# Conv matmul schedule on the tensor engine: the 252 matmuls of an image spread evenly over all 32 units, with derived tile hand-over points

A Trainium2 kernel in raw Bass, reviewed for correctness before it was run.

## The reference

~~~python
import numpy as np
import jax
import jax.numpy as jnp
def _softmax(x, axis=-1):
    return jax.nn.softmax(x, axis=axis)
def _gelu(x):
    return jax.nn.gelu(x, approximate=True)
def _silu(x):
    return jax.nn.silu(x)
def _sigmoid(x):
    return jax.nn.sigmoid(x)
def _layernorm(x, axis=-1, eps=1e-05):
    m = jnp.mean(x, axis=axis, keepdims=True)
    v = jnp.var(x, axis=axis, keepdims=True)
    return (x - m) / jnp.sqrt(v + eps)
def _scatter_add(tgt, idx, src, axis=0):
    return tgt.at[idx].add(src)
def _segment_sum(src, seg, n):
    return jax.ops.segment_sum(src, seg, n)
kernel_name = 'mk_conv_preact_d2_conv_nhwc256_r2_d50e73'
def setup_inputs(seed: int=0):
    np.random.seed(seed)
    _w = jnp.asarray
    def _rec_inputs():
        import jax
        import jax.numpy as jnp
        _gk = jax.random.key(seed)
        x = -8.268e-05 + 0.9999 * jax.random.normal(jax.random.fold_in(_gk, 1), (32, 56, 56, 128), jnp.float32)
        return x
    x = _rec_inputs()
    def _L0_conv_setup():
        import jax, jax.numpy as jnp
        import numpy as np
        WIN = (7, 7)
        SHIFT = (3, 3)
        HEADS = 8
        def _rel_pos_index(wh, ww):
            ch, cw = np.meshgrid(np.arange(wh), np.arange(ww), indexing='ij')
            coords = np.stack([ch, cw]).reshape(2, -1)
            rel = (coords[:, :, None] - coords[:, None, :]).transpose(1, 2, 0)
            rel[:, :, 0] += wh - 1
            rel[:, :, 1] += ww - 1
            rel[:, :, 0] *= 2 * ww - 1
            return rel.sum(-1)
        def _attn_mask(pad_H, pad_W, ws, ss):
            m = np.zeros((pad_H, pad_W))
            h_slices = ((0, -ws[0]), (-ws[0], -ss[0]), (-ss[0], None))
            w_slices = ((0, -ws[1]), (-ws[1], -ss[1]), (-ss[1], None))
            cnt = 0
            for h in h_slices:
                for w in w_slices:
                    m[h[0]:h[1], w[0]:w[1]] = cnt
                    cnt += 1
            m = m.reshape(pad_H // ws[0], ws[0], pad_W // ws[1], ws[1])
            m = m.transpose(0, 2, 1, 3).reshape(-1, ws[0] * ws[1])
            diff = m[:, None, :] - m[:, :, None]
            return np.where(diff != 0, -100.0, 0.0).astype(np.float32)
        key = jax.random.key(seed)
        ks = jax.random.split(key, 6)
        B, H, W, C = (32, 56, 56, 128)
        return {'x': jax.random.normal(ks[0], (B, H, W, C), jnp.float32), 'qkv_weight': jax.random.normal(ks[1], (3 * C, C), jnp.float32) * 0.02, 'qkv_bias': jax.random.normal(ks[2], (3 * C,), jnp.float32) * 0.02, 'proj_weight': jax.random.normal(ks[3], (C, C), jnp.float32) * 0.02, 'proj_bias': jax.random.normal(ks[4], (C,), jnp.float32) * 0.02, 'rel_pos_table': jax.random.normal(ks[5], ((2 * WIN[0] - 1) * (2 * WIN[1] - 1), HEADS), jnp.float32) * 0.02}
    _L0_conv_all = _L0_conv_setup()
    _L0_conv_in = {k: v for k, v in _L0_conv_all.items() if k in ('qkv_weight', 'qkv_bias', 'proj_weight', 'proj_bias', 'rel_pos_table')}
    del _L0_conv_all
    def _L1_conv_setup():
        import jax, jax.numpy as jnp
        import numpy as np
        K_SIZE = 3
        CH_IN = 128
        NFILT = 128
        def _magnitude_aware_weight(w):
            scale = jax.lax.stop_gradient(jnp.mean(jnp.abs(w), axis=(0, 1, 2), keepdims=True))
            bw_no_grad = scale * jnp.sign(w)
            clipped = jnp.clip(w, -1.0, 1.0)
            return jax.lax.stop_gradient(bw_no_grad) - jax.lax.stop_gradient(clipped) + clipped
        key = jax.random.key(seed)
        k1, k2 = jax.random.split(key)
        x = jax.random.normal(k1, (32, 56, 56, CH_IN), dtype=jnp.float32)
        stdv = 1.0 / np.sqrt(K_SIZE * K_SIZE * CH_IN)
        w = jax.random.normal(k2, (K_SIZE, K_SIZE, CH_IN, NFILT), dtype=jnp.float32) * stdv
        pruning_mask = jnp.ones((K_SIZE * K_SIZE * CH_IN, NFILT), dtype=jnp.float32)
        return {'x': x, 'w': w, 'pruning_mask': pruning_mask}
    _L1_conv_all = _L1_conv_setup()
    _L1_conv_in = {k: v for k, v in _L1_conv_all.items() if k in ('w', 'pruning_mask')}
    del _L1_conv_all
    return {'x': x, 'L0_conv_qkv_weight': _L0_conv_in['qkv_weight'], 'L0_conv_qkv_bias': _L0_conv_in['qkv_bias'], 'L0_conv_proj_weight': _L0_conv_in['proj_weight'], 'L0_conv_proj_bias': _L0_conv_in['proj_bias'], 'L0_conv_rel_pos_table': _L0_conv_in['rel_pos_table'], 'L1_conv_w': _L1_conv_in['w'], 'L1_conv_pruning_mask': _L1_conv_in['pruning_mask']}
def reference(x, L0_conv_qkv_weight, L0_conv_qkv_bias, L0_conv_proj_weight, L0_conv_proj_bias, L0_conv_rel_pos_table, L1_conv_w, L1_conv_pruning_mask):
    import jax
    import jax.numpy as jnp
    def _L0_conv_ref(x, qkv_weight, qkv_bias, proj_weight, proj_bias, rel_pos_table):
        import jax, jax.numpy as jnp
        import numpy as np
        WIN = (7, 7)
        SHIFT = (3, 3)
        HEADS = 8
        def _rel_pos_index(wh, ww):
            ch, cw = np.meshgrid(np.arange(wh), np.arange(ww), indexing='ij')
            coords = np.stack([ch, cw]).reshape(2, -1)
            rel = (coords[:, :, None] - coords[:, None, :]).transpose(1, 2, 0)
            rel[:, :, 0] += wh - 1
            rel[:, :, 1] += ww - 1
            rel[:, :, 0] *= 2 * ww - 1
            return rel.sum(-1)
        def _attn_mask(pad_H, pad_W, ws, ss):
            m = np.zeros((pad_H, pad_W))
            h_slices = ((0, -ws[0]), (-ws[0], -ss[0]), (-ss[0], None))
            w_slices = ((0, -ws[1]), (-ws[1], -ss[1]), (-ss[1], None))
            cnt = 0
            for h in h_slices:
                for w in w_slices:
                    m[h[0]:h[1], w[0]:w[1]] = cnt
                    cnt += 1
            m = m.reshape(pad_H // ws[0], ws[0], pad_W // ws[1], ws[1])
            m = m.transpose(0, 2, 1, 3).reshape(-1, ws[0] * ws[1])
            diff = m[:, None, :] - m[:, :, None]
            return np.where(diff != 0, -100.0, 0.0).astype(np.float32)
        B, H, W, C = x.shape
        ws, ss = (list(WIN), list(SHIFT))
        for i in range(2):
            if (H, W)[i] <= ws[i]:
                ws[i] = (H, W)[i]
                ss[i] = 0
        hd = C // HEADS
        pad_b = (ws[0] - H % ws[0]) % ws[0]
        pad_r = (ws[1] - W % ws[1]) % ws[1]
        x = jnp.pad(x, ((0, 0), (0, pad_b), (0, pad_r), (0, 0)))
        pad_H, pad_W = (H + pad_b, W + pad_r)
        shifted = ss[0] + ss[1] > 0
        if shifted:
            x = jnp.roll(x, (-ss[0], -ss[1]), axis=(1, 2))
        nWh, nWw = (pad_H // ws[0], pad_W // ws[1])
        nW, N = (nWh * nWw, ws[0] * ws[1])
        x = x.reshape(B, nWh, ws[0], nWw, ws[1], C).transpose(0, 1, 3, 2, 4, 5).reshape(B * nW, N, C)
        qkv = x @ qkv_weight.T + qkv_bias
        qkv = qkv.reshape(B * nW, N, 3, HEADS, hd).transpose(2, 0, 3, 1, 4)
        q, k, v = (qkv[0], qkv[1], qkv[2])
        q = q * hd ** (-0.5)
        attn = jnp.einsum('whnd,whmd->whnm', q, k)
        rpb = rel_pos_table[np.asarray(_rel_pos_index(ws[0], ws[1]))]
        attn = attn + jnp.transpose(rpb, (2, 0, 1))[None]
        if shifted:
            mask = jnp.asarray(_attn_mask(pad_H, pad_W, ws, ss))
            attn = attn.reshape(B, nW, HEADS, N, N) + mask[None, :, None]
            attn = attn.reshape(B * nW, HEADS, N, N)
        attn = jax.nn.softmax(attn, axis=-1)
        x = jnp.einsum('whnm,whmd->whnd', attn, v).transpose(0, 2, 1, 3).reshape(B * nW, N, C)
        x = x @ proj_weight.T + proj_bias
        x = x.reshape(B, nWh, nWw, ws[0], ws[1], C).transpose(0, 1, 3, 2, 4, 5).reshape(B, pad_H, pad_W, C)
        if shifted:
            x = jnp.roll(x, (ss[0], ss[1]), axis=(1, 2))
        return x[:, :H, :W, :]
    def _L1_conv_ref(x, w, pruning_mask):
        import jax, jax.numpy as jnp
        import numpy as np
        K_SIZE = 3
        CH_IN = 128
        NFILT = 128
        def _magnitude_aware_weight(w):
            scale = jax.lax.stop_gradient(jnp.mean(jnp.abs(w), axis=(0, 1, 2), keepdims=True))
            bw_no_grad = scale * jnp.sign(w)
            clipped = jnp.clip(w, -1.0, 1.0)
            return jax.lax.stop_gradient(bw_no_grad) - jax.lax.stop_gradient(clipped) + clipped
        kernel = _magnitude_aware_weight(w) * pruning_mask.reshape(K_SIZE, K_SIZE, CH_IN, NFILT)
        out = jax.lax.conv_general_dilated(x, kernel, window_strides=(1, 1), padding='SAME', dimension_numbers=('NHWC', 'HWIO', 'NHWC'))
        return out
    def _gn(v, G=32, eps=1e-05):
        B_, H_, W_, C_ = v.shape
        g = v.reshape(B_, H_, W_, G, C_ // G)
        m = jnp.mean(g, axis=(1, 2, 4), keepdims=True)
        s = jnp.var(g, axis=(1, 2, 4), keepdims=True)
        return ((g - m) / jnp.sqrt(s + eps)).reshape(v.shape)
    def _ln_c(v, eps=1e-06):
        m = jnp.mean(v, axis=-1, keepdims=True)
        s = jnp.var(v, axis=-1, keepdims=True)
        return (v - m) / jnp.sqrt(s + eps)
    def _ln_t(v, eps=1e-05):
        m = jnp.mean(v, axis=-1, keepdims=True)
        s = jnp.var(v, axis=-1, keepdims=True)
        return (v - m) / jnp.sqrt(s + eps)
    def _to_tokens(v):
        B_, H_, W_, C_ = v.shape
        return v.reshape(B_, H_ * W_, C_)
    def _from_tokens(t, like):
        return t.reshape(like.shape)
    x = x + _L0_conv_ref(_gn(x), L0_conv_qkv_weight, L0_conv_qkv_bias, L0_conv_proj_weight, L0_conv_proj_bias, L0_conv_rel_pos_table)
    x = x + _L1_conv_ref(_gn(x), L1_conv_w, L1_conv_pruning_mask)
    return x
_drawn_inputs = setup_inputs
def setup_inputs(seed=0):
    import zlib
    import numpy as np
    out = dict(_drawn_inputs(seed))
    spreads = {}
    factors = {'L0_conv_qkv_weight': 6.827,
     'L0_conv_qkv_bias': 8.0,
     'L0_conv_proj_weight': 6.132,
     'L0_conv_proj_bias': 3.231,
     'L0_conv_rel_pos_table': 8.0}
    for name, (base, spread) in spreads.items():
        noise = np.random.default_rng([zlib.crc32(name.encode()), seed]).standard_normal(out[name].shape)
        drawn = base * np.exp(spread * noise) if base else spread * noise
        out[name] = jnp.asarray(drawn.astype(out[name].dtype))
    for name, factor in factors.items():
        out[name] = (out[name] * factor).astype(out[name].dtype)
    return out
~~~

## The kernel before

This version passed the check below.

Parts that the change does not touch are left out, as marked.

~~~python
from contextlib import ExitStack
from itertools import product
import concourse.bass as bass
from concourse import mybir
ALU = mybir.AluOpType
ACT = mybir.ActivationFunctionType
AX = mybir.AxisListType
F32 = mybir.dt.float32
F16 = mybir.dt.float16
I32 = mybir.dt.int32
RMAX = bass.bass_isa.ReduceOp.max
IMGS, H, W, C = 32, 56, 56, 128
WIN, SHIFT, HEADS = 7, 3, 8
N = WIN * WIN
HD = C // HEADS
ROWS = H // WIN
NWIN = W // WIN
WP = NWIN // 2
PAIRS = HEADS // 2
UNITS = ROWS * PAIRS
ODD = 64
QP = ODD + N
RT = WIN * W
PT_SLOTS = 6
OUT_SLOTS = 2
SUM_COLS = 2 * N
SUM_PARTS = NWIN // 2
TAPS = 9
PLANES, KW = 4, 3
TILE_ROWS = 8
TILES = H // TILE_ROWS
TP = TILE_ROWS * W
TPAIRS = TILE_ROWS // 2
PP = TPAIRS * W
SUB = 4
SP_ = TP // SUB
PAD = W + 2
EPS = 1e-5
TINY = 1e-30
RSQRT_SEED = 0x5F3759DF
NEWTON = 3
WRAP = W - SHIFT
LAG_T = 2
VALUES_AT, NORMED_AT = 5, 8
MID, END = 0, 1
PROJ_AT = 9
G2_JOBS = ((6, END), (7, MID))
NORM2_AT = 9
VHI_AT, VLO_AT = 10, 12
TIN_JOBS = ((10, END), (12, END), (14, MID), (14, END), (15, MID), (17, MID), (18, END))
G1_JOBS = ((21, MID), (22, END))
NORM1_AT, HI_AT, LO_AT = 23, 24, 26
CONV_AT, CONV_STEPS = 12, 4
TOUT_LAG = 0
PLANE_ORDER = (1, 0, 2, 3)
CONV_PARTS = ((0, 2, 4), (3, 4, 5), (2, 2, 2), (6, 6, 0))
STEADY = 2
def live(i, shift=0):
    return not isinstance(i, int) or 0 <= i + shift < IMGS
def need(eng, sem, value):
    if not isinstance(value, int) or value > 0:
        eng.wait_ge(sem, value)
def misc_jobs(i):
    jobs = []
    for r in range(ROWS):
        turn, u = divmod(PROJ_AT + PAIRS * r, UNITS)
        if live(i, -turn):
            jobs.append(((u, END), "proj", r))
    for k in range(TILES):
        turn, u = tile_turned(k)
        if live(i, -1 - turn):
            jobs.append(((u, END), "tout", k))
    for shift, kind, places in ((-1, "gn2", G2_JOBS), (1, "tin", TIN_JOBS), (1, "gn1", G1_JOBS)):
        if live(i, shift):
            jobs.extend((place, kind, n) for n, place in enumerate(places))
    return sorted(jobs)
def tile_done(k):
    return divmod(CONV_AT + CONV_STEPS * (k + 1) - 1, UNITS)
def tile_turned(k):
    return divmod(CONV_AT + CONV_STEPS * (k + 1) + TOUT_LAG, UNITS)
def half_done(k):
    return divmod(CONV_AT + CONV_STEPS * (k + 1) - 2, UNITS)
def misc_number(i, kind, index):
    if isinstance(i, int):
        before, order = sum(len(misc_jobs(j)) for j in range(-1, i)), misc_jobs(i)
    else:
        order = misc_jobs(STEADY)
        before = i * len(order) + (sum(len(misc_jobs(j)) for j in range(-1, STEADY)) - STEADY * len(order))
    return before + [job[1:] for job in order].index((kind, index))
def misc_at(i, u, places=(MID, END)):
    return [job[1:] for job in misc_jobs(i if isinstance(i, int) else STEADY) if job[0][0] == u and job[0][1] in places]
def row_of(i, u, first):
    r, rest = divmod(u - first, PAIRS)
    turn, r = divmod(r, ROWS)
    return (i + turn) * ROWS + r if rest == 0 and live(i, turn) else None
def roll_pieces(rows, row0=0):
    cut = min(max(WRAP - row0, 0), rows)
    for a, b in ((0, cut), (cut, rows)):
        for c, d in ((0, WRAP), (WRAP, W)):
            if b > a:
                yield slice(a, b), slice(c, d), (row0 + a + SHIFT) % H, (c + SHIFT) % W
def build_block(nc, x, wqkv, bqkv, wproj, bproj, table, wconv, prune, ident_d, group_d, parity_d, mask_d, out):
    with ExitStack() as ctx:
        def sb(name, shape, dt=F32):
            return ctx.enter_context(nc.sbuf_tensor(name, shape, dt))
        def pb(name, shape):
            return ctx.enter_context(nc.psum_tensor(name, shape, F32))
        def sem(name):
            return ctx.enter_context(nc.semaphore(name))
        scores_ps = pb("scores_ps", [128, 2, 512])
        probsT_ps = pb("probsT_ps", [128, 512])
        attn_ps = pb("attn_ps", [128, 512])
        conv_ps = pb("conv_ps", [128, PLANES, 256])
        qkv_ps = pb("qkv_ps", [128, 512])
        misc_ps = pb("misc_ps", [128, 512])
        ident = sb("ident", [128, 128])
        group = sb("group", [128, 128])
        parity = sb("parity", [128, 2])
        three_halves, zero = sb("three_halves", [128, 1]), sb("zero", [128, 1])
        b_in = sb("b_in", [128, 4])
        wT_hi = sb("wT_hi", [128, 3, C], F16)
        wT_lo = sb("wT_lo", [128, 3, C], F16)
        w_proj = sb("w_proj", [128, C])
        head_ones = sb("head_ones", [128, SUM_PARTS, 2 * HD])
        w_max = sb("w_max", [128, 4])
        w_inv = sb("w_inv", [128, 4])
        bv2 = sb("bv2", [128, 2])
        q_scale, q_bias = sb("q_scale", [128, 1]), sb("q_bias", [128, 1])
        k_scale, k_bias = sb("k_scale", [128, 2]), sb("k_bias", [128, 2])
        out_bias = sb("out_bias", [128, 1])
        scaled_bias = sb("scaled_bias", [128, 1])
        bias = sb("bias", [128, 2, PAIRS, WP, 2, N])
        wc_hi = sb("wc_hi", [128, PLANES * KW, C], F16)
        wc_lo = sb("wc_lo", [128, PLANES * KW, C], F16)
        wc_scale = sb("wc_scale", [128, 1])
        x_in = sb("x_in", [SP_, TILES * SUB, C])
        x_of = [sb(f"x_{n}", [128, H, W]) for n in range(3)]
        result = sb("result", [128, TP])
        x_n = sb("x_n", [128, H + 2, W])
        tok_hi = sb("tok_hi", [128, ROWS * NWIN, ODD], F16)
        tok_lo = sb("tok_lo", [128, ROWS * NWIN, ODD], F16)
        plane = sb("plane", [128, 2, PLANES, TPAIRS, W])
        plane_hi = sb("plane_hi", [128, PLANES, H // 2, PAD], F16)
        plane_lo = sb("plane_lo", [128, PLANES, H // 2, PAD], F16)
        m_1, m_sum, m_diff = sb("m_1", [128, PP]), sb("m_sum", [128, PP]), sb("m_diff", [128, PP])
        conv_y = sb("conv_y", [128, TPAIRS, 2, W])
        x_out = sb("x_out", [SP_, OUT_SLOTS * SUB, C])
        q = sb("q", [128, 2, NWIN, N])
        k = sb("k", [128, 2, NWIN, 2, N])
        v = sb("v", [128, 2, NWIN, PAIRS, 2 * HD])
        s_sb = sb("s_sb", [128, 4, WP, 2, N])
        s_max = sb("s_max", [128, 4, 2 * WP])
        probs = sb("probs", [128, 2, WP, 2, ODD])
        probsT = sb("probsT", [128, PT_SLOTS, NWIN, N])
        recip = sb("recip", [128, SUM_COLS])
        recip_wide = sb("recip_wide", [128, RT])
        o_sb = sb("o_sb", [128, WIN, W])
        class Norm:
            def __init__(self, name, chunks, uses):
                self.uses = uses
                self.stats = sb(f"{name}_stats", [128, chunks, 6])
                self.mv = sb(f"{name}_mv", [128, 2])
                self.mean = sb(f"{name}_mean", [128, 1])
                self.dev = sb(f"{name}_dev", [128, 1])
                self.var = sb(f"{name}_var", [128, 2])
                self.ve = sb(f"{name}_ve", [128, 1])
                self.half = sb(f"{name}_half", [128, 1])
                self.y = sb(f"{name}_y", [128, 1])
                self.t = sb(f"{name}_t", [128, 1])
                self.shift = sb(f"{name}_shift", [128, 1])
                self.stat = sem(f"{name}_stat")
                self.mv_raw = sem(f"{name}_mv_raw")
                self.mv_ready = sem(f"{name}_mv_ready")
                self.var_ready = sem(f"{name}_var_ready")
                self.ready = sem(f"{name}_ready")
                self.ready_steps = sem(f"{name}_steps")
                self.newton = sem(f"{name}_newton")
                self.applied = sem(f"{name}_applied")
        gn1, gn2 = Norm("gn1", TILES, ROWS), Norm("gn2", ROWS + 1, TILES)
        gn1.kept_out, gn2.kept_out = zero, out_bias
        const_in = sem("const_in")
        setup_v = sem("setup_v")
        rel_zeroed = sem("rel_zeroed")
        tap_sums, channel_max = sem("tap_sums"), sem("channel_max")
        qkv_scaled, proj_turned, proj_scaled = sem("qkv_scaled"), sem("proj_turned"), sem("proj_scaled")
        setup_pe = sem("setup_pe")
        setup_pool, zeroed = sem("setup_pool"), sem("zeroed")
# ... lines 188 to 217 left out
        def flat(t):
            return t[:].rearrange("p a b -> p (a b)")
        wc_raw = flat(x_of[1])[:, 0:TAPS * C].rearrange("p (t c) -> p t c", c=C)
        wc_mask = flat(x_of[1])[:, TAPS * C:2 * TAPS * C].rearrange("p (t c) -> p t c", c=C)
        wc_k = flat(x_of[2])[:, 0:TAPS * C].rearrange("p (t c) -> p t c", c=C)
        wc_clip = flat(x_of[2])[:, TAPS * C:2 * TAPS * C].rearrange("p (t c) -> p t c", c=C)
        wc_u = flat(x_of[1])[:, 0:PLANES * KW * C].rearrange("p (t c) -> p t c", c=C)
        early = plane[:].rearrange("p s j r w -> p (s j r w)")
        w_in, w_f = (early[:, j * 4 * C:(j + 1) * 4 * C].rearrange("p (t c) -> p t c", c=C) for j in range(2))
# ... lines 227 to 243 left out
        def _(sp):
# ... lines 245 to 266 left out
            def body(i):
                for u in range(UNITS):
                    row = row_of(i, u, VALUES_AT + 1)
                    if row is not None:
                        sp.wait_ge(recip_ready, row + 1)
                        need(sp, o_ready, row)
# ... lines 273 to 276 left out
                    for kind, t in misc_at(i, u):
                        if kind == "tin" and live(i, 2):
                            sp.wait_ge(misc_ready, misc_number(i, kind, t) + 1)
                            sp.dma_start(x_in[:, t * SUB:(t + 1) * SUB, :], x_tiles[i + 2, t]).then_inc(x_loaded[t], 16)
# ... lines 281 to 290 left out
        def _(pool):
# ... lines 292 to 296 left out
            for e in range(2):
                for copy in range(PAIRS):
                    diagonal = flat(head_ones)[ODD * e:ODD * e + ODD, e * HD + copy::2 * HD + PAIRS]
                    nc.gpsimd.memset(diagonal, 1.0).then_inc(head_consts, 1)
                pool.wait_ge(head_consts, 1 + PAIRS * (e + 1))
            pool.wait_ge(const_in, 16 * N_CONST)
            for m in range(N):
# ... lines 304 to 320 left out
            def body(i):
                for u in range(UNITS):
                    if live(i):
                        pool.wait_ge(max_ready, i * UNITS + u + 1)
                        s = s_sb[0:QP, u % 4].rearrange("p w h m -> p (w h) m")
                        top = s_max[0:QP, u % 4].unsqueeze(2).to_broadcast((QP, 2 * WP, N))
                        nc.gpsimd.tensor_tensor(s, s, top, ALU.subtract).then_inc(sub_ready, 1)
                    for gn, jobs, shift in ((gn1, G1_JOBS, 1), (gn2, G2_JOBS, -1)):
                        if u == jobs[1][0] + 1 and live(i, shift):
                            newton(gn, i + shift)
                    t, half = divmod(u - NORM2_AT, 2)
                    if 0 <= t < TILES and live(i, -1):
                        number = (i - 1) * TILES + t
                        if half == 0:
                            if t == 0:
                                pool.wait_ge(gn2.ready, i)
                                need(pool, plane_ready, (i - 1) * TILES * 2)
                                if live(i):
                                    pool.wait_ge(tok_lo_ready, (i + 1) * ROWS)
                                pool.sem_inc(pool_held, 1)
# ... lines 341 to 352 left out
                    row = u - NORM1_AT
                    if 0 <= row < ROWS and live(i, 1):
                        if row == 0:
                            pool.wait_ge(gn1.ready, i + 2)
# ... lines 357 to 366 left out
        def _(act):
# ... lines 368 to 374 left out
            def evacuate_probsT(i, g, slot):
                act.wait_ge(probsT_ready, g + 1)
                if g >= PT_SLOTS:
                    act.wait_ge(attn_ready, (g - PT_SLOTS) // PAIRS + 1)
                nc.scalar.copy(probsT[:, g % PT_SLOTS], probsT_ps[:].rearrange("p (w n) -> p w n", n=ODD)[:, :, 0:N])\
                    .then_inc(probsT_sb, 1)
            def misc(i, u, place):
                for kind, t in misc_at(i, u, (place,)):
                    number = misc_number(i, kind, t)
                    if kind == "tin":
# ... lines 385 to 389 left out
                    if kind == "tout":
                        img = i - 1 - tile_turned(t)[0]
                        act.wait_ge(misc_ready, number + 1)
                        turn, slot = divmod(img * TILES + t, OUT_SLOTS)
                        need(act, x_stored[slot], 16 * turn)
                        nc.scalar.copy(x_out[:, slot * SUB:(slot + 1) * SUB, :],
                                       misc_ps[0:SP_, :].rearrange("p (s c) -> p s c", s=SUB))\
                            .then_inc(misc_free, 1)
            def body(i):
                for u in range(UNITS):
                    row_ends = u % PAIRS == (LAG_T - 1) % PAIRS
                    if row_ends and live(i, 0 if u >= LAG_T else -1):
                        evacuate_probsT(i, i * UNITS + (u - LAG_T), u - LAG_T)
                    if live(i, 0 if u >= 1 else -1):
                        exp_unit(i, i * UNITS + (u - 1), u - 1)
                    for t in range(TILES):
                        turn, at = half_done(t)
                        if u == at and live(i, -1 - turn):
                            number = (i - 1 - turn) * TILES + t
                            act.wait_ge(conv_half, number + 1)
                            need(act, conv_sums, number * 4)
                            if number == 0:
                                act.wait_ge(scaled_bias_ready, 1)
                            nc.scalar.activation(m_1[:], conv_ps[:, 1, 0:PP], ACT.Identity, bias=scaled_bias[:])\
                                .then_inc(m1_ready, 1)
                    if not row_ends and live(i, 0 if u >= LAG_T else -1):
                        evacuate_probsT(i, i * UNITS + (u - LAG_T), u - LAG_T)
                    misc(i, u, MID)
                    r, j = divmod(u, PAIRS)
                    if live(i, 0 if r < ROWS - 1 else 1):
                        number, slot = (i * ROWS + (r + 1)) * 4 + j, (r + 1) % 2
                        act.wait_ge(qkv_ready, number + 1)
# ... lines 422 to 438 left out
                    row = u - HI_AT
                    if 0 <= row < ROWS and live(i, 1):
                        act.wait_ge(gn1.applied, (i + 1) * ROWS + row + 1)
                        need(act, qkv_ready, (i * ROWS + row + 1) * 4)
                        nc.scalar.copy(
                            tok_hi[:, row * NWIN:(row + 1) * NWIN, 0:N].rearrange("p w (r c) -> p w r c", c=WIN),
                            x_n[:, 1 + row * WIN:1 + (row + 1) * WIN, :].rearrange("p r (w c) -> p w r c", c=WIN))\
                            .then_inc(tok_hi_ready, 1)
                    t, half = divmod(u - VHI_AT, 2)
                    if 0 <= t < TILES and live(i, -1):
                        act.wait_ge(plane_ready, ((i - 1) * TILES + t) * 2 + half + 1)
                        need(act, conv_ready, (i - 2) * TILES + t + 1)
# ... lines 451 to 455 left out
        def _(dve):
# ... lines 457 to 516 left out
            step(vec.tensor_tensor(wc_k, wc_k, wc_inv.unsqueeze(1).to_broadcast(wide), ALU.mult))
            g0, g1, g2 = (wc_k[:, KW * j:KW * (j + 1), :] for j in range(3))
            u0, u1, u2, u3 = (wc_u[:, KW * j:KW * (j + 1), :] for j in range(PLANES))
            step(vec.tensor_tensor(u0, g0, g2, ALU.add))
            step(vec.tensor_tensor(u1, u0, g1, ALU.add))
            step(vec.tensor_tensor(u2, u0, g1, ALU.subtract))
            step(vec.tensor_scalar(wc_u[:, KW:3 * KW, :], wc_u[:, KW:3 * KW, :], 0.5, None, ALU.mult))
            step(vec.tensor_copy(u0, g0))
            step(vec.tensor_copy(u3, g2))
# ... lines 526 to 528 left out
            for a in range(2):
                for pair in range(PAIRS):
                    two = rel[0:QP, 2 * pair:2 * pair + 2, :]
                    last = vec.tensor_tensor(bias[0:QP, a, pair], two.unsqueeze(1).to_broadcast((QP, WP, 2, N)),
# ... lines 533 to 570 left out
            def body(i):
                for u in range(UNITS):
                    row = row_of(i, u, VALUES_AT + 1)
                    if row is not None:
                        dve.wait_ge(attn_ready, row + 1)
                        need(dve, recip_wide_in, 16 * SUM_PARTS * row)
                        vec.reciprocal(recip[:], attn_ps[:, RT:RT + SUM_COLS]).then_inc(recip_ready, 1)
                    row = row_of(i, u, NORMED_AT)
                    if row is not None:
                        dve.wait_ge(recip_wide_in, 16 * SUM_PARTS * (row + 1))
                        vec.tensor_tensor(o_sb[:].rearrange("p r (w c) -> p w r c", c=WIN),
                                          attn_ps[:, 0:RT].rearrange("p (w r c) -> p w r c", r=WIN, c=WIN),
                                          recip_wide[:].rearrange("p (w r c) -> p w r c", r=WIN, c=WIN), ALU.mult)\
                            .then_inc(o_ready, 1)
                    if live(i):
                        g = i * UNITS + u
                        dve.wait_ge(scores_ready, g + 1)
                        need(dve, probs_ready, g - 3)
                        edge = int(u // PAIRS == ROWS - 1)
                        vec.tensor_tensor(s_sb[0:QP, u % 4].rearrange("p w h m -> p (w h m)"),
                                          scores_ps[0:QP, u % 2, 0:WP * 2 * N],
                                          bias[0:QP, edge, u % PAIRS].rearrange("p w h m -> p (w h m)"), ALU.add)\
                            .then_inc(biased, 1)
                        dve.wait_ge(biased, g + 1)
                        vec.tensor_reduce(s_max[0:QP, u % 4], s_sb[0:QP, u % 4].rearrange("p w h m -> p (w h) m"),
                                          AX.X, ALU.max).then_inc(max_ready, 1)
                    t, half = divmod(u - VLO_AT, 2)
                    if 0 <= t < TILES and live(i, -1):
                        dve.wait_ge(plane_hi_ready, ((i - 1) * TILES + t) * 2 + half + 1)
                        two, at = slice(2 * half, 2 * half + 2), slice(t * TPAIRS, (t + 1) * TPAIRS)
                        vec.tensor_tensor(plane_lo[:, two, at, 1:W + 1], plane[:, t % 2, two],
                                          plane_hi[:, two, at, 1:W + 1], ALU.subtract).then_inc(plane_lo_ready, 1)
                    for t in range(TILES):
                        turn, at = half_done(t)
                        if u == at and live(i, -1 - turn):
                            number = (i - 1 - turn) * TILES + t
                            dve.wait_ge(m1_ready, number + 1)
                            need(dve, conv_sums, number * 4)
# ... lines 609 to 615 left out
                    for kind, t in misc_at(i, u):
                        number = misc_number(i, kind, t)
                        if kind == "proj":
# ... lines 619 to 625 left out
                            for rows, cols, y0, x0 in pieces:
                                n, m = rows.stop - rows.start, cols.stop - cols.start
                                at = x_img[:, y0:y0 + n, x0:x0 + m]
                                last = vec.scalar_tensor_tensor(out=at, in0=proj[:, rows, cols], scalar=w_max[:, 3:4],
                                                                in1=at, op0=ALU.mult, op1=ALU.add)
                            last.then_inc(misc_free, 1)
                            dve.wait_ge(misc_free, number + 1)
# ... lines 633 to 644 left out
                    for t in range(TILES):
                        turn, at = tile_done(t)
                        if u == at and live(i, -1 - turn):
                            img = i - 1 - turn
                            number = img * TILES + t
                            m = [conv_ps[:, j, 0:PP] for j in range(PLANES)]
                            y = [conv_y[:, :, odd, :] for odd in range(2)]
                            dve.wait_ge(conv_ready, number + 1)
# ... lines 653 to 660 left out
                            dve.wait_ge(conv_sums, number * 4 + 4)
                            if t > 0 or not isinstance(img, int) or img > 0:
                                before = i - turn + (tile_turned(t - 1)[0] if t > 0 else tile_turned(TILES - 1)[0] - 1)
                                dve.wait_ge(misc_ready, misc_number(before, "tout", (t - 1) % TILES) + 1)
                            vec.scalar_tensor_tensor(out=result[:], in0=conv_y[:].rearrange("p r a w -> p (r a w)"),
                                                     scalar=wc_scale[:], in1=flat(x_of[img % 3])[:, t * TP:(t + 1) * TP],
                                                     op0=ALU.mult, op1=ALU.add).then_inc(conv_out, 1)
                    turn, row = divmod(u - LO_AT, UNITS)
                    if row < ROWS and live(i, 1 + turn):
                        dve.wait_ge(tok_hi_ready, (i + 1 + turn) * ROWS + row + 1)
                        at = slice(row * NWIN, (row + 1) * NWIN)
                        vec.tensor_tensor(
                            tok_lo[:, at, 0:N].rearrange("p w (r c) -> p w r c", c=WIN),
                            x_n[:, 1 + row * WIN:1 + (row + 1) * WIN, :].rearrange("p r (w c) -> p w r c", c=WIN),
                            tok_hi[:, at, 0:N].rearrange("p w (r c) -> p w r c", c=WIN), ALU.subtract)\
                            .then_inc(tok_lo_ready, 1)
            def channel_scales():
# ... lines 678 to 683 left out
        @block.tensor
        def _(pe):
            mm = nc.tensor.matmul
            pe.wait_ge(const_in, 16 * N_CONST)
            pe.wait_ge(tap_sums, 1)
            mm(misc_ps[:, 0:C], ones, wc_sum, start=True, stop=True).then_inc(setup_pe, 1)
            pe.wait_ge(qkv_scaled, 1)
            for t in range(3):
                nc.tensor.transpose(misc_ps[:, t * C:(t + 1) * C], w_f[:, t, :], ident[:])
            nc.tensor.transpose(misc_ps[:, 3 * C:4 * C], w_in[:, 3, :], ident[:]).then_inc(setup_pe, 1)
            pe.wait_ge(proj_turned, 1)
            nc.tensor.transpose(misc_ps[:, 0:C], w_f[:, 3, :], ident[:])
            mm(misc_ps[:, C:C + 2], w_in[:, 3, :], bv2[:], start=True, stop=True).then_inc(setup_pe, 1)
            pe.wait_ge(proj_scaled, 1)
            nc.tensor.transpose(misc_ps[:, 0:C], w_in[:, 3, :], ident[:]).then_inc(setup_pe, 1)
            pe.wait_ge(scales_ready, 1)
            def three(out_ps, pairs_of_parts):
                for n, (w, t) in enumerate(pairs_of_parts):
                    last = mm(out_ps, w, t, start=(n == 0), stop=(n == 2))
                return last
            def scores(i, u):
                g, (r, pair) = i * UNITS + u, divmod(u, PAIRS)
                if pair == 0:
                    pe.wait_ge(qkv_free, (i * ROWS + r) * 4 + 2)
                need(pe, biased, g)
                for w in range(NWIN):
                    for n in range(2):
                        p0, at = ODD * (w % 2), slice((pair + n) * 32, (pair + n) * 32 + 32)
                        last = mm(scores_ps[p0:p0 + N, (u + n) % 2, (w // 2) * 2 * N:(w // 2 + 1) * 2 * N],
                                  q[at, r % 2, w, :], k[at, r % 2, w].rearrange("p e m -> p (e m)"),
                                  start=True, stop=True)
                        if w == NWIN - 1:
                            last.then_inc(scores_ready, 1)
            def turn_probs(i, u):
                g = i * UNITS + u
                pe.wait_ge(probs_ready, g + 1)
                need(pe, probsT_sb, g)
                for w in range(WP):
                    last = nc.tensor.transpose(probsT_ps[:, w * 128:w * 128 + QP],
                                               probs[0:QP, u % 2, w].rearrange("p e m -> p (e m)"), ident[0:QP, 0:QP])
                last.then_inc(probsT_ready, 1)
            def values(row):
                if row == 0:
                    pe.wait_ge(head_consts, 1 + 2 * PAIRS)
                pe.wait_ge(probsT_sb, (row + 1) * PAIRS)
                pe.wait_ge(qkv_free, (row + 1) * 4)
                need(pe, o_ready, row)
                for w, pair in product(range(NWIN), range(PAIRS)):
                    parts = slice(2 * HD * pair, 2 * HD * (pair + 1))
                    mm(attn_ps[parts, w * N:(w + 1) * N], v[:, row % 2, w, pair, :],
                       probsT[:, (row * PAIRS + pair) % PT_SLOTS, w, :], start=True, stop=True)
                for a, pair in product(range(SUM_PARTS), range(PAIRS)):
                    parts = slice(2 * HD * pair, 2 * HD * (pair + 1))
                    last = mm(attn_ps[parts, RT:RT + SUM_COLS], head_ones[:, a, :],
                              probsT[:, (row * PAIRS + pair) % PT_SLOTS, 2 * a:2 * a + 2, :].rearrange("p w n -> p (w n)"),
                              start=(a == 0), stop=(a == SUM_PARTS - 1))
                last.then_inc(attn_ready, 1)
            def qkv(i, u):
                r, j = divmod(u, PAIRS)
                row = (r + 1) % ROWS
                number = (i * ROWS + (r + 1)) * 4 + j
                need(pe, qkv_free, number)
                if j == 0:
                    pe.wait_ge(tok_lo_ready, i * ROWS + (r + 1) + 1)
                wins = slice(row * NWIN, (row + 1) * NWIN)
                if j < 2:
                    hi, lo = tok_hi[:, wins, 0:N], tok_lo[:, wins, 0:N]
                    last = three(qkv_ps[:, 0:RT].rearrange("p (w n) -> p w n", n=N),
                                 ((wT_hi[:, j, :], hi), (wT_hi[:, j, :], lo), (wT_lo[:, j, :], hi)))
                else:
                    runs = [(b * C, slice(0, 128), (j - 2) * 4 + b) for b in range(4)]
                    if j == 3:
                        runs[3:] = [(3 * C, slice(0, ODD), NWIN - 1), (3 * C, slice(ODD, 128), 0)]
                    for col, parts, w in runs:
                        at, width = (row * NWIN + w) * ODD, parts.stop - parts.start
                        hi, lo = (t[:].rearrange("p w n -> p (w n)")[:, at:at + width] for t in (tok_hi, tok_lo))
                        last = three(qkv_ps[parts, col:col + C],
                                     ((hi, wT_hi[:, 2, :]), (lo, wT_hi[:, 2, :]), (hi, wT_lo[:, 2, :])))
                last.then_inc(qkv_ready, 1)
            def misc(i, u, kind, t):
                number = misc_number(i, kind, t)
                need(pe, misc_free, number)
                if kind == "tin":
                    pe.wait_ge(x_loaded[t], (i + 2) * 16)
                    for s in range(SUB):
                        last = nc.tensor.transpose(misc_ps[:, s * 128:s * 128 + SP_], x_in[:, t * SUB + s, :],
                                                   ident[0:SP_, 0:SP_])
                if kind == "tout":
                    img = i - 1 - tile_turned(t)[0]
                    pe.wait_ge(conv_out, img * TILES + t + 1)
                    for s in range(SUB):
                        last = nc.tensor.transpose(misc_ps[0:SP_, s * C:(s + 1) * C], result[:, s * SP_:(s + 1) * SP_], ident[:])
                if kind == "proj":
                    pe.wait_ge(o_ready, i * ROWS + (t + 1 if u >= PROJ_AT else t + 1 - ROWS))
                    last = mm(misc_ps[:, 0:RT], w_proj[:], flat(o_sb), start=True, stop=True)
                if kind in ("gn1", "gn2"):
                    gn, img = (gn1, i + 1) if kind == "gn1" else (gn2, i - 1)
                    if t == 0:
                        pe.wait_ge(gn.mv_ready, img + 1)
                    else:
                        pe.wait_ge(gn.var_ready, (img + 1) * 3)
                    last = mm(misc_ps[:, 0:2], group[:], gn.mv[:] if t == 0 else gn.var[:], start=True, stop=True)
                last.then_inc(misc_ready, 1)
            def conv(i, u, place):
                turn = 0 if u >= CONV_AT else 1
                k, at = divmod(u + turn * UNITS - CONV_AT, CONV_STEPS)
                img = i - 1 - turn
                if k >= TILES or not live(img):
                    return
                first = sum(map(sum, CONV_PARTS[:at])) + sum(CONV_PARTS[at][:place])
                for n in range(first, first + CONV_PARTS[at][place]):
                    j, (part, dx) = PLANE_ORDER[n // (3 * KW)], divmod(n % (3 * KW), KW)
                    if n == 0:
                        need(pe, conv_sums, (img * TILES + k) * 4)
                    half, rest = divmod(n, 2 * 3 * KW)
                    if rest == 0:
                        pe.wait_ge(plane_hi_ready, (img * TILES + k) * 2 + half + 1)
                    if rest == 2 * KW:
                        pe.wait_ge(plane_lo_ready, (img * TILES + k) * 2 + half + 1)
                    w, p = ((wc_hi, plane_hi), (wc_lo, plane_hi), (wc_hi, plane_lo))[part]
                    last = mm(conv_ps[:, j, 0:PP].rearrange("p (r w) -> p r w", w=W), w[:, j * KW + dx, :],
                              p[:, j, k * TPAIRS:(k + 1) * TPAIRS, dx:dx + W],
                              start=(n % (3 * KW) == 0), stop=(n % (3 * KW) == 3 * KW - 1))
                    if n == 2 * 3 * KW - 1:
                        last.then_inc(conv_half, 1)
                    if n == PLANES * 3 * KW - 1:
                        last.then_inc(conv_ready, 1)
            def body(i):
                for u in range(UNITS):
                    if u % 2 == 0 and live(i):
                        scores(i, u)
                    conv(i, u, 0)
                    if live(i, 0 if u >= LAG_T else -1):
                        turn_probs(i if u >= LAG_T else i - 1, (u - LAG_T) % UNITS)
                    for job in misc_at(i, u, (MID,)):
                        misc(i, u, *job)
                    conv(i, u, 1)
                    if live(i, 0 if u // PAIRS < ROWS - 1 else 1):
                        qkv(i, u)
                    conv(i, u, 2)
                    for job in misc_at(i, u, (END,)):
                        misc(i, u, *job)
                    row = row_of(i, u, VALUES_AT)
                    if row is not None:
                        values(row)
            def channel_scales():
                pe.wait_ge(setup_done, 1)
                nc.tensor.transpose(conv_ps[:, 0, 0:C], wc_chmax, ident[:]).then_inc(setup_pe, 1)
            over_images(pe, body, channel_scales)
N_CONST = 12 + 2 * WIN
_INS = ["x", "L0_conv_qkv_weight", "L0_conv_qkv_bias", "L0_conv_proj_weight", "L0_conv_proj_bias",
        "L0_conv_rel_pos_table", "L1_conv_w", "L1_conv_pruning_mask"]
def _constants():
    import numpy as np
    c = np.arange(C)
    ident = np.eye(C, dtype=np.float32)
    group = (c[:, None] // 4 == c[None, :] // 4).astype(np.float32) / 4
    parity = np.stack([(c // HD) % 2 == e for e in range(2)], axis=1).astype(np.float32)
    side = np.zeros((H, W))
    cuts = ((0, H - WIN), (H - WIN, H - SHIFT), (H - SHIFT, H))
    for a, (y0, y1) in enumerate(cuts):
        for b, (x0, x1) in enumerate(cuts):
            side[y0:y1, x0:x1] = 3 * a + b
    mask = np.zeros((128, 2, WP, N), np.float32)
    for a, row in enumerate((0, ROWS - 1)):
        for w in range(NWIN):
            s = side[row * WIN:(row + 1) * WIN, w * WIN:(w + 1) * WIN].reshape(-1)
            p0 = ODD * (w % 2)
            mask[p0:p0 + N, a, w // 2] = np.where(s[:, None] != s[None, :], -100.0, 0.0)
    return {"ident": ident, "group": group, "parity": parity, "mask": mask}
def kernel(**inputs):
    import numpy as _np
    import concourse.bacc as _bacc
    from concourse import mybir as _mybir
    from concourse.bass_utils import run_bass_kernel_spmd as _run
    nc = _bacc.Bacc("TRN2", target_bir_lowering=False, num_devices=1)
    arrays, args = {}, []
    for name, a in [(n, inputs[n]) for n in _INS] + list(_constants().items()):
        a = _np.ascontiguousarray(a)
        arrays[f"in_{name}_dram"] = a
        args.append(nc.dram_tensor(f"in_{name}_dram", a.shape, _mybir.dt.from_np(a.dtype), kind="ExternalInput").ap())
    args.append(nc.dram_tensor("out_0_dram", (IMGS, H, W, C), F32, kind="ExternalOutput").ap())
    build_block(nc, *args)
    r = _run(nc, [arrays], core_ids=[0])
    return r.results[0]["out_0_dram"]
~~~

## The change

The convolution of one image is 7 tiles of 36 matmuls. Previously these ran in 28 of the 32 units, 6 or 12 at a time. The change numbers all 252 matmuls in a row and gives each unit 7 or 8 of them, split over three places by fractions in `CONV_PLACES`. `tile_done`, `half_done` and `tile_turned` are now computed from the place where a tile's last or middle matmul lands, so the vector and scalar engines follow the new schedule.

~~~diff
--- before.py
+++ after.py
@@ -49,12 +49,12 @@
 VHI_AT, VLO_AT = 10, 12
 TIN_JOBS = ((10, END), (12, END), (14, MID), (14, END), (15, MID), (17, MID), (18, END))
 G1_JOBS = ((21, MID), (22, END))
 NORM1_AT, HI_AT, LO_AT = 23, 24, 26
-CONV_AT, CONV_STEPS = 12, 4
-TOUT_LAG = 0
+CONV_AT = 12
 PLANE_ORDER = (1, 0, 2, 3)
-CONV_PARTS = ((0, 2, 4), (3, 4, 5), (2, 2, 2), (6, 6, 0))
+CONV_PLACES = ((0, 1 / 3), (1 / 4, 7 / 12), (1 / 3, 2 / 3), (1 / 2, 1))
+CONV_MMS = PLANES * 3 * KW
 STEADY = 2
 def live(i, shift=0):
     return not isinstance(i, int) or 0 <= i + shift < IMGS
 def need(eng, sem, value):
@@ -73,14 +73,23 @@
     for shift, kind, places in ((-1, "gn2", G2_JOBS), (1, "tin", TIN_JOBS), (1, "gn1", G1_JOBS)):
         if live(i, shift):
             jobs.extend((place, kind, n) for n, place in enumerate(places))
     return sorted(jobs)
+def conv_span(at, place):
+    n0, n1 = (TILES * CONV_MMS * (at + n) // UNITS for n in range(2))
+    cuts = [n0, *(n0 + round((n1 - n0) * c) for c in CONV_PLACES[at % PAIRS]), n1]
+    return cuts[place], cuts[place + 1]
+def conv_place(n):
+    return next((at, place) for at in range(UNITS) for place in range(3)
+                if conv_span(at, place)[0] <= n < conv_span(at, place)[1])
 def tile_done(k):
-    return divmod(CONV_AT + CONV_STEPS * (k + 1) - 1, UNITS)
+    at, place = conv_place((k + 1) * CONV_MMS - 1)
+    return divmod(CONV_AT + at + (place == 2), UNITS)
 def tile_turned(k):
-    return divmod(CONV_AT + CONV_STEPS * (k + 1) + TOUT_LAG, UNITS)
+    turn, u = tile_done(k)
+    return divmod(turn * UNITS + u + 1, UNITS)
 def half_done(k):
-    return divmod(CONV_AT + CONV_STEPS * (k + 1) - 2, UNITS)
+    return divmod(CONV_AT + conv_place(k * CONV_MMS + CONV_MMS // 2 - 1)[0] + 1, UNITS)
 def misc_number(i, kind, index):
     if isinstance(i, int):
         before, order = sum(len(misc_jobs(j)) for j in range(-1, i)), misc_jobs(i)
     else:
@@ -785,14 +794,13 @@
                     last = mm(misc_ps[:, 0:2], group[:], gn.mv[:] if t == 0 else gn.var[:], start=True, stop=True)
                 last.then_inc(misc_ready, 1)
             def conv(i, u, place):
                 turn = 0 if u >= CONV_AT else 1
-                k, at = divmod(u + turn * UNITS - CONV_AT, CONV_STEPS)
                 img = i - 1 - turn
-                if k >= TILES or not live(img):
+                if not live(img):
                     return
-                first = sum(map(sum, CONV_PARTS[:at])) + sum(CONV_PARTS[at][:place])
-                for n in range(first, first + CONV_PARTS[at][place]):
+                for number in range(*conv_span(u + turn * UNITS - CONV_AT, place)):
+                    k, n = divmod(number, CONV_MMS)
                     j, (part, dx) = PLANE_ORDER[n // (3 * KW)], divmod(n % (3 * KW), KW)
                     if n == 0:
                         need(pe, conv_sums, (img * TILES + k) * 4)
                     half, rest = divmod(n, 2 * 3 * KW)
~~~

## The check

The check is the build for the chip, then a run in the instruction-level simulator with its race detector on. The run must end, and the outputs must be finite and agree with the reference within bounds. The ways it can end:

A. it passes
B. a data race: two accesses to the same memory (SBUF, PSUM or DRAM) that nothing orders, a PSUM bank conflict among them
C. a semaphore race: a wait that different increments can meet, or an increment or clear that is not ordered with a wait and can change what the wait sees
D. deadlock or hang: instructions wait on each other for ever, whether the build finds the cycle, the simulator stops, or the run times out
E. NaN or inf turns up in an output or on the way
F. wrong values: finite, but they differ from the reference by more than the check allows
G. a read of memory that was never written or still holds another tile's data, or an access out of bounds
H. the build refuses the kernel: no space, an operand or instruction that the hardware rules do not allow, or a check of the builder such as low-precision accumulation
I. the chip stops the program with an error

## The review, before the run

**Span arithmetic.** `conv_span` starts at 252·at//32, giving 0, 7, 15, 23, 31, 39, 47, … 244, 252. Each unit's cuts begin at `n0` and end at `n1`, so every matmul is issued once and in order. `u + turn * UNITS - CONV_AT` covers 0..31. This part is safe.

**Derived points.**
- `half_done`: 15, 19, 24, 28, then 1, 6, 10 of the next turn.
- `tile_done`: 17, 21, 26, 30, then 3, 7, 11.
- `tile_turned`: 18, 22, 27, 31, then 4, 8, 12.

**`misc_ps`.** `tout` now shares an END slot with `tin` at u=12 and u=18, and with `gn1` at u=22. `sorted` gives every engine the same order. `need(pe, misc_free, number)` serialises the bank. Safe.

**`result`.** Each `tout` (18, 22, 27, 31, 36, 40, 44) comes before the next `tile_done`. The `before` formula uses `tile_turned(t - 1)[0]`, which still names the right trip. Safe.

**`plane_hi` / `plane_lo`.** Matmul 6 moves into u=12, place 2. Its `plane_lo_ready` comes from the DVE at u=12, ahead of that unit's misc jobs, and needs nothing from PE that is not already issued. The scalar engine's overwrite waits on `conv_ready` of the image before. Safe.

**`conv_ps`, the least trusted place.** It has a single buffer. The first matmul of a tile waits with `if n == 0: need(pe, conv_sums, (img * TILES + k) * 4)`. The last of those increments come from the DVE's `tile_done` section, which reads planes 2 and 3 after `conv_ready`. In the DVE body that section stands after `for kind, t in misc_at(i, u)`. The old schedule ended each tile at place 1 of its last unit, and began the next at place 1 of the following unit. The DVE therefore had a unit boundary in which to finish. Tiles now meet inside a unit, even inside one place.

First boundary, body(1), img 0:
- at=4 is u=16, with n0=31 and n1=39. `CONV_PLACES[0]` gives cuts 31, 31, 34, 39.
- Place 2 therefore issues 34, 35, 36, 37, 38. Matmul 35 ends tile 0. Matmul 36 is tile 1, n=0, and waits for `conv_sums` ≥ 4.
- `tile_done(0)` is 12 + 4 + 1 = 17, so the DVE supplies the last sums late in u=17.
- Before that section, the DVE must pass the misc jobs of u=17: `tin` 5 at `(17, MID)` and `proj` r=2 at `(17, END)`, since 9 + 4·2 = 17.
- The DVE's `proj` branch reads the tensor engine's product in `misc_ps`, then executes `dve.wait_ge(misc_free, number + 1)`. That count includes the `tin` of u=17, whose transposes PE issues at u=17 MID.
- PE is in order and still at u=16, place 2, so it issues neither job.

PE waits for the DVE's u=17 sums, and the DVE waits for PE's u=17 misc jobs. Nobody else increments `conv_sums`. The Trainium skill's overview says that engines run separate instruction streams and synchronise only through semaphores. Nothing else can break this cycle.

The fault is systematic:
- Matmul 72 falls in u=21, place 1. `tile_done(1)` is u=21, behind `proj` r=3 at `(21, END)`, which PE issues after place 1.
- Matmul 108 falls in u=25, place 2. The DVE must first pass `proj` r=4 at `(25, END)`.

**Could something fail earlier?** Units 0 to 15 of body(1) keep their old misc jobs. Their conv matmuls wait only on planes produced in the same or earlier units. Scores for u=17 are issued at the start of PE's u=16, so the DVE does reach the misc loop of u=17. No unordered access to `conv_ps` appears, because the guards remain in place and are merely unsatisfiable.

**Numerics and operands.** The `start`/`stop` flags follow `n % 9` as before. Shapes and dtypes are unchanged.

Chances: A 3%, B 1%, C 1%, D 93%, E 0%, F 1%, G 0%, H 1%, I 0%.

Forecast: D

## The result

The version deadlocked.

~~~text
DeadlockException: Deadlock detected!
simulate(): machine quiescent with 13 timeline(s) still parked — deadlock:
  core 0 I-190: parked on SemWait { wait: SyncWait { sync_type: semaphore, id: 139, ant_name: Some("misc_ready"), wait_mode: sem_ge_imm, wait_value: Some(36), wait_reg: None }, receive_overhead_ns: 0 }
  core 0 I-21811: parked on SemWait { wait: SyncWait { sync_type: semaphore, id: 139, ant_name: Some("misc_ready"), wait_mode: sem_ge_imm, wait_value: Some(37), wait_reg: None }, receive_overhead_ns: 7 }
  core 0 I-21812: parked on DeviceAcquire { device: Engine { engine: DVE, component: WAIT_STAGE }, role: OTHER, parts: DeviceParts { mask: 65535, mode: 0 } }
  core 0 I-21814: parked on DeviceAcquire { device: Engine { engine: DVE, component: WAIT_STAGE }, role: OTHER, parts: DeviceParts { mask: 65535, mode: 0 } }
  core 0 I-21816: parked on DeviceAcquire { device: Engine { engine: DVE, component: WAIT_STAGE }, role: OTHER, parts: DeviceParts { mask: 65535, mode: 0 } }
  core 0 I-2793: parked on SemWait { wait: SyncWait { sync_type: semaphore, id: 147, ant_name: Some("max_ready"), wait_mode: sem_ge_imm, wait_value: Some(51), wait_reg: None }, receive_overhead_ns: 35 }
  core 0 I-2794: parked on DeviceAcquire { device: Engine { engine: Pool, component: WAIT_STAGE }, role: OTHER, parts: DeviceParts { mask: 65535, mode: 0 } }
  core 0 I-2795: parked on DeviceAcquire { device: Engine { engine: Pool, component: WAIT_STAGE }, role: OTHER, parts: DeviceParts { mask: 65535, mode: 0 } }
  core 0 I-2797: parked on DeviceAcquire { device: Engine { engine: Pool, component: WAIT_STAGE }, role: OTHER, parts: DeviceParts { mask: 65535, mode: 0 } }
  core 0 I-2798: parked on DeviceAcquire { device: Engine { engine: Pool, component: WAIT_STAGE }, role: OTHER, parts: DeviceParts { mask: 65535, mode: 0 } }
  core 0 I-2800: parked on DeviceAcquire { device: Engine { engine: Pool, component: WAIT_STAGE }, role: OTHER, parts: DeviceParts { mask: 65535, mode: 0 } }
  core 0 I-37279: parked on SemWait { wait: SyncWait { sync_type: semaphore, id: 166, ant_name: Some("conv_sums"), wait_mode: sem_ge_imm, wait_value: Some(4), wait_reg: None }, receive_overhead_ns: 12 }
  core 0 I-8417: parked on SemWait { wait: SyncWait { sync_type: semaphore, id: 150, ant_name: Some("probsT_ready"), wait_mode: sem_ge_imm, wait_value: Some(48), wait_reg: None }, receive_overhead_ns: 4 }
  Core 0: PE waits for DVE, DVE waits for PE.
[cut]
~~~

## The repair

A later version passed the same check. Against the failing version:

~~~diff
--- before.py
+++ after.py
@@ -795,19 +795,21 @@
                 last.then_inc(misc_ready, 1)
             def conv(i, u, place):
                 turn = 0 if u >= CONV_AT else 1
                 img = i - 1 - turn
                 if not live(img):
                     return
                 for number in range(*conv_span(u + turn * UNITS - CONV_AT, place)):
                     k, n = divmod(number, CONV_MMS)
                     j, (part, dx) = PLANE_ORDER[n // (3 * KW)], divmod(n % (3 * KW), KW)
-                    if n == 0:
+                    if n == 0 and img * TILES + k > 0:
+                        pe.wait_ge(conv_sums, (img * TILES + k - 1) * 4 + 1)
+                    if n == 2 * 3 * KW:
                         need(pe, conv_sums, (img * TILES + k) * 4)
                     half, rest = divmod(n, 2 * 3 * KW)
                     if rest == 0:
                         pe.wait_ge(plane_hi_ready, (img * TILES + k) * 2 + half + 1)
                     if rest == 2 * KW:
                         pe.wait_ge(plane_lo_ready, (img * TILES + k) * 2 + half + 1)
                     w, p = ((wc_hi, plane_hi), (wc_lo, plane_hi), (wc_hi, plane_lo))[part]
                     last = mm(conv_ps[:, j, 0:PP].rearrange("p (r w) -> p r w", w=W), w[:, j * KW + dx, :],
                               p[:, j, k * TPAIRS:(k + 1) * TPAIRS, dx:dx + W],
~~~

## Why

**The places in code order.** On the tensor engine (PE), `conv(i, u, 2)` stands before `for job in misc_at(i, u, (END,))`, and both stand before everything in the next unit. On the vector engine (DVE), the `tile_done` section stands after `for kind, t in misc_at(i, u)` of the same unit.

**The arithmetic.**
- In trip 1, u=16 gives at=4. The span is 31 to 39, and the cuts are 31, 31, 34, 39.
- Place 2 therefore issues matmuls 34 to 38. Matmul 35 ends tile 0 of image 0, and matmul 36 is tile 1, n=0.
- Before matmul 36, PE executes `need(pe, conv_sums, (img * TILES + k) * 4)`, which is a wait for 4.
- `conv_place(35)` is (4, 2), so `tile_done(0)` is u=17. The tile's sums are complete only in that DVE section, which itself waits for `number * 4 + 4`.

**What DVE must pass first.** Trip -1 has 9 misc jobs and trip 0 has 15, so trip 1 starts at number 24. Counting down the sorted list puts `tin` 5 at 35, at `(17, MID)`, and `proj` 2 at 36, at `(17, END)`. A wait for `misc_ready` ≥ 37 is thus the wait for the `proj` product of u=17.

**The cycle.** PE, still in u=16, waits for sums that DVE makes late in u=17. DVE, in the misc loop of u=17, waits for a matmul that PE issues at the end of u=17.

The message agrees. One instruction is parked on `conv_sums` at 4. I-21811 is parked on `misc_ready` at 37, with DVE instructions queued behind it. The tool adds "PE waits for DVE, DVE waits for PE."

**The bystanders.**
- `misc_ready` at 36 fits the SP's reload after `tin` 5.
- `max_ready` at 51 is Pool at u=18.
- `probsT_ready` at 48 is the scalar engine at u=17, waiting for PE's `turn_probs`.

**Why the old schedule held.** Tile 0 ended in u=15, place 1, and tile 1 began in u=16, place 1. PE had therefore issued all of u=15's misc jobs before it waited for u=15's sums.

**The repair.** It splits the one guard in two.
- At n=0, PE waits only for `(img * TILES + k - 1) * 4 + 1`, the previous tile's first sum. `half_done(0)` is u=15, and that DVE section stands before u=15's misc loop, so PE at u=16 can be answered.
- At n=18, `if n == 2 * 3 * KW:` asks for all four sums. For tile 1 that is matmul 54, in u=18, place 2. By then PE has issued every job of u=17, so DVE can reach its sums.

This is a cure. `PLANE_ORDER` computes planes 1 and 0 in the first half and planes 2 and 3 in the second. With 256 fp32 values per plane, each half fills one 2 KiB bank. PE may thus refill one bank while DVE still reads the other, and the passing run had the race detector on. The `plane_hi_ready` and `plane_lo_ready` waits and the `mm` call are only context.

**What is not settled.** The lines that increment `conv_sums`, and DVE's wait in the `proj` branch, are left out. That the first sum is made in the DVE `half_done` section, and that it follows the last read of planes 1 and 0, is inferred from `half_done`, the repair and its pass. The later boundaries that count out as the same cycle, at matmuls 72 and 108, were not run.

## On a chip

The chip would hang too. The cycle is in the code's own semaphore waits, and the Trainium skill's "Debugging Trainium Hangs" names an unsatisfiable set of dependencies or semaphore waits as a cause of hangs, which end in an execute timeout. No chip run is shown.

## The review in hindsight

The review was right. The deciding step was to lay matmul 36 and `tile_done(0)` on the unit grid and then ask what DVE must pass first: "PE is in order and still at u=16, place 2, so it issues neither job." The log confirms that trip, that unit and the value 4.

One detail is off. The review holds DVE at `dve.wait_ge(misc_free, number + 1)` and lists `tin` 5 among the jobs it must pass. The tool shows DVE parked one step earlier, on `misc_ready` at 37, which is the `proj` product itself. The wait at 36 fits SP, and DVE, being in order, is not parked on a wait of its own for `tin` 5. The value 37 still counts `tin` 5's increment, so the review was right that PE must issue that job first. The wait DVE stopped on is in lines left out, and the cycle is the same either way.

The review's further sites, matmuls 72 and 108, follow from the printed arithmetic but were never reached.

## What to carry to other kernels

When a schedule of fixed program positions is moved, check every wait of an in-order engine against where the other engine's increment stands in its own program, including the unrelated waits in front of that increment. A guard that was free while producer and consumer met at a unit boundary can close a cycle once they meet inside a unit. If a buffer is freed in parts, check whether the wait for each part can stand where that part is overwritten; in PSUM, check too that a part being refilled shares no bank and quadrant with a part still being read. Here the two halves of `conv_ps`, one bank each, got their own guards, and the check passed.
